# A change to a kernel

A Trainium2 kernel in raw Bass. Each change is traced through the code before it is run; then its result is given, and at the end why.

## The inputs

From the reference program:

~~~python
kernel_name = 'mk_adaln_d1_jaxref_r4_08cac4'
~~~

The reference program's inputs, by name, type and shape:

~~~text
L0_attn_X: float32 [2, 2048, 512]
L0_attn_S_n: float32 [2, 512]
L0_attn_W_Q: float32 [512, 512]
L0_attn_hh_b: float32 [512]
L0_attn_gn_weight: float32 [512]
L0_attn_gn_bias: float32 [512]
L0_ffn_lut: float32 [16]
L0_ffn_gate_idx: int32 [1376, 512]
L0_ffn_up_idx: int32 [1376, 512]
L0_ffn_down_idx: int32 [512, 1376]
L0_c: float32 [2, 512]
L0_wmod: float32 [512, 3072]
~~~

## The kernel

This version passes the check below. Parts that the changes do not touch are left out, as marked.

~~~python
from contextlib import ExitStack, contextmanager
import numpy as np
import concourse.bass as bass
from concourse import mybir
F32 = mybir.dt.float32
F16 = mybir.dt.float16
I32 = mybir.dt.int32
ALU = mybir.AluOpType
ACT = mybir.ActivationFunctionType
AX = mybir.AxisListType.X
RMAX = bass.bass_isa.ReduceOp.max
P = 128
BATCH, T, C = 2, 2048, 512
BLK = 512
A = BLK // P
K = C // P
NB = T // BLK
# ... lines 18 to 21 left out
ROPE = 64
S = 2
# ... lines 24 to 28 left out
SA, CA, GA, SB, CB, GB = range(6)
NCH = 3 * J
AHEAD = 4
SUMMED = AHEAD * NB + 6
# ... lines 33 to 35 left out
class Steps:
    def __init__(self, eng, sem):
        self.eng, self.sem, self.base, self.n = eng, sem, 0, 0
    def mark(self, ins):
        ins.then_inc(self.sem, 1)
        self.n += 1
    def wait(self):
        self.eng.wait_ge(self.sem, self.base + self.n)
# ... lines 44 to 54 left out
def reach(eng, sem, value):
    if not isinstance(value, int) or value > 0:
        eng.wait_ge(sem, value)
def build(nc, x, wq, hh_b, gn_w, gn_b, lut, idx, c_t, wmod, cos, sin, out):
    x2_dram = nc.dram_tensor("x2_dram", (BATCH, NB, P, A * C), F32, kind="Internal").ap()
    bias_dram = nc.dram_tensor("bias_dram", (BATCH, P, K * C), F32, kind="Internal").ap()
    x_toks = x.rearrange("b (m a p) n -> b m p a n", p=P, a=A)
    x2_rows = x2_dram.rearrange("b m p (q n) -> b m p q n", q=A)
    out_rows = out.rearrange("b (m p q) n -> b m p q n", p=P, q=A)
    with ExitStack() as ctx:
        def sb(name, shape, dt):
            return ctx.enter_context(nc.sbuf_tensor(name, shape, dt))
        def sem(name):
            return ctx.enter_context(nc.semaphore(name))
# ... lines 69 to 72 left out
        mod_w = [w_all[:, at * BLK:at * BLK + 2 * K * C].bitcast(F32).rearrange("p (k n) -> p k n", k=K)
# ... lines 74 to 76 left out
        h2 = [sb(f"h2_{h}", [P, S, K, BLK], F16) for h in range(2)]
        work = sb("work", [P, 2 * A * C], F32)
        H = work[:, 0:A * C].rearrange("p (a n) -> p a n", a=A)
        hq_all = work[:, A * C:2 * A * C].bitcast(F16)
        hq = [hq_all[:, h * K * BLK:(h + 1) * K * BLK].rearrange("p (k n) -> p k n", k=K) for h in range(2)]
        R = [sb(f"R{i}", [P, A * C], F32) for i in range(2)]
        xa = sb("xa", [P, A, C], F32)
        h32 = sb("h32", [P, 2, BLK], F32)
        sq = sb("sq", [P, 2, BLK], F32)
        WQ = [sb(f"WQ{h}", [P, K, C], F16) for h in range(2)]
        cosT = sb("cosT", [P, T // P * (ROPE // 2)], F32)
        sinT = sb("sinT", [P, T // P * (ROPE // 2)], F32)
        hhS = sb("hhS", [P, C], F32)
        gaB = sb("gaB", [P, BATCH, C], F32)
        gbB = sb("gbB", [P, BATCH, C], F32)
# ... lines 92 to 94 left out
        gnw = sb("gnw", [P, K], F32)
# ... lines 96 to 105 left out
        mv = sb("mv", [P, A, 2], F32)
        ls = sb("ls", [P, 5, A], F32)
        gs = sb("gs", [P, 4, A * GRP], F32)
        col = sb("col", [P, 16], F32)
        hd = sb("hd", [P, S, BLK], F32)
        ps = ctx.enter_context(nc.psum_tensor("ps", [P, 8 * BLK], F32))
        def bank(i):
            return ps[:, i * BLK:(i + 1) * BLK]
        GU, TB, QY = (0, 1, 2, 3), (4, 5), (6, 7)
        def part(t, i):
            return t[:, i * BLK:(i + 1) * BLK]
        onehot = [hid[i][:, 0:LUT * BLK].rearrange("p (v h n) -> p v h n", v=V, h=2) for i in range(2)]
        idx_sum = [hid[i][:, LUT * BLK:(LUT + 4) * BLK].bitcast(I32).rearrange("p (h n) -> p h n", h=2)
# ... lines 119 to 124 stand in the diff
        pairs = [[part(work, g) for g in range(8)], [part(R[g // 4], g % 4) for g in range(8)]]
        (c_wqmax, c_wqall, c_sq, c_isq, c_s, c_is, c_sh, c_kappa, c_kappa2, c_e, c_tmp) = \
            (col[:, i:i + 1] for i in range(11))
        def idx_loaded(w, par):
            if isinstance(w, int) and w < SUMMED:
                return 16 * (w - par) + 32
            return 8 * (w - par) + 16 + 8 * SUMMED
        x_in = sem("x_in"); x_in_h = sem("x_in_h"); rows_in = [sem("rows_in0"), sem("rows_in1")]
# ... lines 133 to 139 stand in the diff
        vec_ready = sem("vec_ready"); row_ready = sem("row_ready")
        wq_max = sem("wq_max"); wq_ready = sem("wq_ready")
        ln_stats = sem("ln_stats"); xn_ready = sem("xn_ready"); xt_ready = sem("xt_ready")
        h32_ready = sem("h32_ready"); hi_ready = sem("hi_ready"); lo_ready = sem("lo_ready")
        q_ready = sem("q_ready"); q_taken = sem("q_taken"); pre_tanh = sem("pre_tanh"); tanh_ready = sem("tanh_ready")
        centered = sem("centered"); squared = sem("squared"); sq_summed = sem("sq_summed")
        g_ready = sem("g_ready"); gt_ready = sem("gt_ready"); x2_ready = sem("x2_ready")
        lut_split = sem("lut_split"); esel_ready = sem("esel_ready"); diag_ready = sem("diag_ready")
        idx_used = sem("idx_used"); idx16_ready = sem("idx16_ready")
        onehot_ready = sem("onehot_ready"); w_sum = sem("w_sum")
        bias_rows_ready = sem("bias_rows_ready"); bias_out = sem("bias_out"); rows_added = [sem("rows_added0"), sem("rows_added1")]
        bit_ready = sem("bit_ready"); w_hi = sem("w_hi"); pool_pairs = sem("pool_pairs")
        pairs_ready = sem("pairs_ready"); w_built = sem("w_built")
        gu_ready = sem("gu_ready"); silu_ready = sem("silu_ready"); hd_ready = sem("hd_ready")
        hid_hi_ready = sem("hid_hi_ready"); hid_ready = sem("hid_ready")
        y_ready = sem("y_ready"); o_ready = sem("o_ready")
        block = ctx.enter_context(nc.Block())
        SELECT_AFTER = [u * 7 // 4 for u in range(NCH - SUMMED)]
        LN_A = [0, 1, 2, 3, 8, 9, 10, 11]
        LN_B = [4, 5, 6, 7, 12, 13, 14, 15]
        R_A = [0, 1, 2, 3, 6, 7, 8, 9]
# ... lines 161 to 169 stand in the diff
                    for d in range(2):
                        sp.dma_start(idx_sum[par][d * HALF:(d + 1) * HALF],
                                     idx[w].rearrange("(h p) n -> p h n", h=2)).then_inc(idx_in[par], 16)
                else:
                    reach(sp, idx_used, w - 1 - SUMMED)
                    sp.dma_start(idx_sel[par], idx[w] if isinstance(w, int) else
                                 idx[bass.ds(w, 1)].squeeze(0)).then_inc(idx_in[par], 16)
            def load_rows(r, src):
                sp.dma_start(R[r].rearrange("p (q n) -> p q n", q=A), src).then_inc(rows_in[r], 16)
            def rows_of_block(b, q):
                return x.rearrange("b (m p q) n -> b q p m n", p=P, q=A)[b, q]
            def x2_of_block(b, q):
                return x2_dram.rearrange("b m p (q n) -> b q p m n", q=A)[b, q]
            sp.dma_start(cT[:], c_t).then_inc(const_in, 16)
            sp.dma_start(lutS[:], lut.partition_broadcast(P)).then_inc(const_in, 16)
            sp.dma_start(hhS[:], hh_b.partition_broadcast(P)).then_inc(const_in, 16)
            sp.dma_start(gnw[:], gn_w).then_inc(const_in, 16)
            sp.dma_start(gnb[:], gn_b).then_inc(const_in, 16)
            wq_f32 = hid[0][:, 0:2 * K * C].bitcast(F32).rearrange("p (k n) -> p k n", k=K)
            mod_v = wmod.rearrange("(k p) (s n) -> s p k n", p=P, s=6)
            def load_mod(s):
                sp.dma_start(mod_w[s], mod_v[s]).then_inc(mod_in[s], 16)
            load_mod(SA)
            sp.dma_start(wq_f32, wq.rearrange("(k p) n -> p k n", p=P)).then_inc(wq_in, 16)
            load_mod(CA)
            load_x(x_toks[0, 0], 0)
            load_idx(0, 0)
            load_idx(1, 1)
            load_mod(GA)
            sp.dma_start(cosT[:], cos).then_inc(rope_in, 16)
            sp.dma_start(sinT[:], sin).then_inc(rope_in, 16)
            load_rows(0, rows_of_block(0, 0))
            for s in (SB, CB, GB):
                load_mod(s)
            for w in range(2, AHEAD):
                load_idx(w, w % 2)
            def store_bias(b):
                sp.wait_ge(bias_rows_ready, b + 1)
                sp.dma_start(bias_dram[b], bias_rows[b]).then_inc(bias_out, 16)
            for q in range(NB):
                if q == 0:
                    store_bias(0)
                if q + 1 < NB:
                    load_x(x_toks[0, q + 1], q + 1)
                    reach(sp, x2_out, 16 * q)
                    load_rows((q + 1) % 2, rows_of_block(0, q + 1))
                last = q == NB - 1
                for w in range(AHEAD * (q + 1), AHEAD * (q + 2) - last):
# ... lines 218 to 238 stand in the diff
            with sp.Fori(SUMMED // 2 + 1, NCH // 2) as i:
                for par in range(2):
                    load_idx(2 * i + par, par)
            load_idx(NCH - 1, 0)
            def load_ffn_block(blk):
                load_x(x2_rows[blk // NB, blk % NB], LN_B[blk])
            def out_rows_of(g, s, first):
                blk = g * S + s
                with sp.Fori(first, first + A // 2) as q:
                    sp.wait_ge(o_ready, blk * A + q + 1)
                    sp.dma_start(out_rows[blk // NB, blk % NB, :, bass.ds(q, 1), :].squeeze(1),
                                 R[R_D[blk] % 2][:, bass.ds(q * C, C)]).then_inc(y_out[R_D[blk] % 2], 16)
            def down_io(g):
                for s in range(S):
# ... lines 253 to 255 left out
                    if g == 0 and s == 1:
                        load_x(x_toks[1, 0], LN_A[NB])
# ... lines 258 to 260 left out
            def load_down_rows(g, s):
                blk = g * S + s
                if g >= 2:
                    sp.wait_ge(y_out[R_D[blk] % 2], 16 * A * (blk // 2))
                load_rows(R_D[blk] % 2, x2_rows[blk // NB, blk % NB])
            for g in range(G):
                if g == 0:
                    sp.wait_ge(w_built, NCH)
                    load_ffn_block(S)
                if g == 1:
                    for q in range(NB):
                        n = NB + q
                        if q == 0:
                            sp.wait_ge(y_out[R_A[n] % 2], 16 * A)
                            load_rows(R_A[n] % 2, rows_of_block(1, 0))
                        if q + 1 < NB:
                            load_x(x_toks[1, q + 1], LN_A[n] + 1)
                            if q == 0:
                                sp.wait_ge(y_out[R_A[n + 1] % 2], 16 * A)
                            reach(sp, x2_out, 16 * n)
                            load_rows(R_A[n + 1] % 2, rows_of_block(1, q + 1))
                        sp.wait_ge(x2_ready, K * (n + 1))
                        sp.dma_start(x2_of_block(1, q), R[R_A[n] % 2].rearrange("p (q n) -> p q n", q=A)) \
                          .then_inc(x2_out, 16)
                    sp.wait_ge(x2_out, 16 * BATCH * NB)
# ... lines 286 to 289 left out
            for r in range(2):
                sp.wait_ge(y_out[r], 16 * A * BATCH * NB // 2)
        @block.gpsimd
        def _(pool):
# ... lines 294 to 298 left out
            nc.gpsimd.tensor_tensor(esel[:], ident[:, 0:HALF], ident[:, HALF:P], ALU.add).then_inc(esel_ready, 1)
            pool.wait_ge(esel_ready, 1)
            pool.wait_ge(lut_split, 1)
            for h in range(2):
                for v_ in range(V):
                    ins = nc.gpsimd.tensor_scalar(diag[:, v_, h * HALF:(h + 1) * HALF], esel[:],
                                                  lutQ[:, h, v_:v_ + 1], None, ALU.mult)
# ... lines 306 to 312 left out
            def some_pairs(w, par):
                pool.wait_ge(bit_ready, w - SUMMED + 1)
                pool.wait_ge(w_built, w - 1)
                for g in range(POOL_PAIRS):
                    ins = nc.gpsimd.tensor_scalar(pairs[par][g], bit[par], lutD[:, g:g + 1],
                                                  lutS[:, 2 * g:2 * g + 1], ALU.mult, ALU.add)
                ins.then_inc(pool_pairs, 1)
            def table_lo(w, par):
                pool.wait_ge(w_hi, w - SUMMED + 1)
                hi, lo = (W[h][:, bass.ds(w * BLK, BLK)] for h in range(2))
                nc.gpsimd.tensor_tensor(lo, pairs[par][0], hi, ALU.subtract).then_inc(w_built, 1)
            def add_bias_rows(n, b):
                r = R_A[n] % 2
                pool.wait_ge(rows_in[r], 16 * (R_A[n] // 2 + 1))
                pool.wait_ge(bias_out, 16 * (b + 1))
                nc.gpsimd.dma_start(R[r][:], bias_dram[b], accum_op=ALU.add).then_inc(rows_added[r], 16)
            split_lo(0, hq[0], hq[1])
            for q in range(NB - 1):
                add_bias_rows(q, 0)
                split_lo(q + 1, hq[0], hq[1])
# ... lines 333 to 338 stand in the diff
                at = u * BLK
                pool.wait_ge(hid_hi_ready, u + 1)
                nc.gpsimd.tensor_tensor(hid[1][:, at:at + BLK], hd[:, u % S], hid[0][:, at:at + BLK],
                                        ALU.subtract).then_inc(hid_ready, 1)
                if u in SELECT_AFTER and w + 1 < NCH:
                    some_pairs(w + 1, (w + 1) % 2)
                if u in SELECT_AFTER:
                    table_lo(w, w % 2)
                    w += 1
            for g in range(G):
                if g == 1:
                    split_lo(LN_A[NB], hq[0], hq[1])
                    for n in range(NB, 2 * NB):
# ... lines 352 to 354 left out
                if g + 1 < G:
                    for s in range(S):
                        split_lo(LN_B[(g + 1) * S + s], h2[0][:, s], h2[1][:, s])
        @block.scalar
        def _(act):
            def norm(m, x_=xa):
                act.wait_ge(ln_stats, m + 1)
                for a in range(A):
                    ins = nc.scalar.activation(x_[:, a], x_[:, a], ACT.Identity,
                                               bias=ls[:, 3, a:a + 1], scale=ls[:, 2, a:a + 1])
                ins.then_inc(xn_ready, 1)
            def affine(m, scale, shift, b, dest, dest_free, banks=TB, halves=(0, 1)):
                for k2 in (2 * h for h in halves):
                    for k in (k2, k2 + 1):
                        act.wait_ge(xt_ready, K * m + k + 1)
                        reach(act, lo_ready, K * m + max(k - 1, 0))
                        nc.scalar.activation(h32[:, k % 2], bank(banks[k % len(banks)]), ACT.Identity,
                                             bias=vec[:, shift, k, b:b + 1], scale=vec[:, scale, k, b:b + 1]) \
                          .then_inc(h32_ready, 1)
                    for k in (k2, k2 + 1):
                        act.wait_ge(h32_ready, K * m + k + 1)
                        if k == 0:
                            dest_free()
                        nc.scalar.activation(dest[:, k], h32[:, k % 2], ACT.Copy).then_inc(hi_ready, 1)
            def tanh(n, a):
                act.wait_ge(pre_tanh, A * n + a + 1)
                nc.scalar.activation(H[:, a], H[:, a], ACT.Tanh, scale=c_isq).then_inc(tanh_ready, 1)
            def square(n, a):
                act.wait_ge(centered, A * n + a + 1)
                reach(act, sq_summed, A * n + max(a - 1, 0))
                nc.scalar.activation(sq[:, a % 2], H[:, a], ACT.Square).then_inc(squared, 1)
            def silu(g, j, s):
                u = (g * J + j) * S + s
                act.wait_ge(gu_ready, u + 1)
                reach(act, hd_ready, u - 1)
                nc.scalar.activation(sg[:, s], bank(GU[2 * s]), ACT.Silu, scale=c_is).then_inc(silu_ready, 1)
# ... lines 391 to 395 left out
            def half_idx(w, par):
                reach(act, onehot_ready, w - 1)
                act.wait_ge(idx_in[par], (w - par) * 16 + 32)
                nc.scalar.activation(idx16[par], idx_sum[par], ACT.Identity, bias=shift[:]).then_inc(idx16_ready, 1)
            def summed_out(w, par):
                act.wait_ge(w_sum, w + 1)
                for half in range(2):
                    rows = slice(half * HALF, (half + 1) * HALF)
                    for h in range(2):
                        ins = nc.scalar.activation(W[h][rows, bass.ds(w * BLK, BLK)],
                                                   bank(GU[2 * par + half])[h * HALF:(h + 1) * HALF], ACT.Copy)
                ins.then_inc(w_built, 1)
            def pair_tables(w, par):
                act.wait_ge(bit_ready, w - SUMMED + 1)
# ... lines 410 to 416 left out
            def make_bias(b):
                for k in range(K):
                    ins = nc.scalar.activation(bias_rows[b][:, k * C:(k + 1) * C], gaB[:, b], ACT.Copy,
# ... lines 420 to 422 left out
            half_idx(0, 0)
            half_idx(1, 1)
            norm(0)
            act.wait_ge(vec_ready, 1)
            affine(0, CA, SA, 0, hq[0], lambda: None)
            act.wait_ge(row_ready, 1)
            make_bias(0)
            half_idx(2, 0)
            def attn_block(q, last):
                w = AHEAD * q
                tanh(q, 0)
                half_idx(w + 3, 1)
                tanh(q, 1); square(q, 0); tanh(q, 2); square(q, 1)
                if not last:
                    norm(q + 1)
                tanh(q, 3)
                summed_out(w, 0)
                square(q, 2); square(q, 3)
                if not last:
                    half_idx(w + 4, 0)
                summed_out(w + 1, 1)
                if not last:
                    affine(q + 1, CA, SA, 0, hq[0], lambda: act.wait_ge(q_ready, A * q + A))
                    half_idx(w + 5, 1)
# ... lines 447 to 476 stand in the diff
            for u in range(S * J):
                hid_hi(0, u // S, u % S)
                if u + 1 < S * J:
                    silu(0, (u + 1) // S, (u + 1) % S)
                if u in SELECT_AFTER and w < NCH:
                    pair_tables(w, w % 2)
                    w += 1
            def gate_units(g, first, end):
                with act.Fori(first, end) as j:
                    for s in range(S):
                        silu(g, j, s)
                        hid_hi(g, j, s)
            for g in range(G):
                if g == 1:
                    norm(LN_A[NB])
                    gate_units(g, 0, 1)
                    affine(LN_A[NB], CA, SA, 1, hq[0], lambda: None)
# ... lines 494 to 498 left out
                    def attn_block(q, last):
                        n, m = NB + q, LN_A[NB] + q
                        tanh(n, 0); tanh(n, 1); square(n, 0); tanh(n, 2); square(n, 1)
                        if not last:
                            norm(m + 1)
# ... lines 504 to 507 left out
                        for h in range(2):
                            if not last:
                                affine(m + 1, CA, SA, 1, hq[0], lambda: act.wait_ge(q_ready, A * n + A), halves=(h,))
# ... lines 511 to 521 left out
                if g + 1 < G:
                    for s in range(S):
                        blk = (g + 1) * S + s
                        norm(LN_B[blk])
                        affine(LN_B[blk], CB, SB, blk // NB, h2[0][:, s], lambda: None, GU)
        @block.vector
        def _(dve):
            steps = Steps(dve, dstep)
            step = steps.step
            v = nc.vector
            def alone():
                v.memset(col[:, 15:16], 0.0)
            def rsqrt(x_, t_, y_, masks_par=None):
                steps.mark(v.tensor_scalar(y_.bitcast(I32), x_.bitcast(I32), -0.5, RSQRT_SEED, ALU.mult, ALU.add))
                for i in range(9):
                    if masks_par is not None and i < V:
                        entry_mask(masks_par, i)
                    steps.wait()
                    if i % 3 == 0:
                        ins = v.tensor_tensor(t_, y_, y_, ALU.mult)
                    elif i % 3 == 1:
                        ins = v.scalar_tensor_tensor(t_, t_, -0.5, x_, ALU.mult, ALU.mult)
                    else:
# ... lines 545 to 551 stand in the diff
                else:
                    dve.wait_ge(x_in_h, 16)
                for a in range(A):
                    ins = v.bn_stats(st[:, a], x_[:, a])
                step(ins)
                alone()
                for a in range(A):
                    ins = v.bn_aggr(mv[:, a], st[:, a])
# ... lines 560 to 566 stand in the diff
                reach(dve, pre_tanh, A * n + a)
                dve.wait_ge(q_ready, A * n + a + 1)
                Q = bank(QY[a % 2])
                half = ROPE // 2
                at = (q * A + a) * half
                cs, sn = cosT[:, bass.ds(at, half)], sinT[:, bass.ds(at, half)]
                Qr = Q[:, 0:ROPE].rearrange("p (i e) -> p e i", e=2)
                rot2 = gs2[:, 0:ROPE].rearrange("p (i e) -> p e i", e=2)
                tmp2 = gs2[:, ROPE:2 * ROPE].rearrange("p (i e) -> p e i", e=2)
                both = lambda t: t.unsqueeze(1).broadcast_to((P, 2, half))
                v.tensor_tensor(rot2, Qr, both(cs), ALU.mult)
                step(v.tensor_tensor(tmp2, Qr, both(sn), ALU.mult))
                v.tensor_tensor(rot2[:, 0], rot2[:, 0], tmp2[:, 1], ALU.subtract)
                step(v.tensor_tensor(rot2[:, 1], rot2[:, 1], tmp2[:, 0], ALU.add))
                v.scalar_tensor_tensor(H[:, a, ROPE:], Q[:, ROPE:], 0.0, hhS[:, ROPE:], ALU.max, ALU.add) \
                 .then_inc(q_taken, 1)
                v.scalar_tensor_tensor(H[:, a, 0:ROPE], gs2[:, 0:ROPE], 0.0, hhS[:, 0:ROPE],
                                       ALU.max, ALU.add).then_inc(pre_tanh, 1)
            def center(n, a):
                dve.wait_ge(tanh_ready, A * n + a + 1)
                Hg = H[:, a].rearrange("p (g e) -> p g e", e=GSZ)
                sums = gs[:, 0, a * GRP:(a + 1) * GRP]
                step(v.tensor_reduce(sums, Hg, axis=AX, op=ALU.add))
                v.scalar_tensor_tensor(Hg, sums.unsqueeze(2).broadcast_to((P, GRP, GSZ)), -1.0 / GSZ, Hg,
                                       ALU.mult, ALU.add) \
                 .then_inc(centered, 1)
            def sum_squares(n, a):
                dve.wait_ge(squared, A * n + a + 1)
                v.tensor_reduce(gs[:, 1, a * GRP:(a + 1) * GRP], sq[:, a % 2].rearrange("p (g e) -> p g e", e=GSZ),
                                axis=AX, op=ALU.add).then_inc(sq_summed, 1)
            def group_scale(n, b, masks_par=None):
                dve.wait_ge(sq_summed, A * n + A)
                step(v.tensor_scalar(gs[:, 1], gs[:, 1], 1.0 / GSZ, EPS, ALU.mult, ALU.add))
                rsqrt(gs[:, 1], gs[:, 2], gs[:, 3], masks_par)
                r = gs[:, 3].rearrange("p (a g) -> p a g", a=A)
                ga = vec[:, GA, :, b].unsqueeze(2).broadcast_to((P, A, GRP))
                step(v.tensor_tensor(r, r, ga, ALU.mult))
# ... lines 604 to 615 stand in the diff
                for v_ in range(V):
                    entry_mask(par, v_)
            def masks_free(w):
                reach(dve, w_sum, w - 1)
                dve.wait_ge(idx16_ready, w + 1)
            def entry_mask(par, v_):
                ins = v.tensor_scalar(onehot[par][:, v_], idx16[par], float(v_), None, ALU.is_equal)
                if v_ == V - 1:
                    ins.then_inc(onehot_ready, 1)
            def low_bit(w, par):
                dve.wait_ge(idx_in[par], idx_loaded(w, par))
                v.tensor_scalar(bit[par], idx_sel[par], 1, None, ALU.bitwise_and).then_inc(bit_ready, 1)
            def build_chunk(w, par, more=True):
                for i in range(3):
# ... lines 630 to 633 left out
                dve.wait_ge(idx_used, w - SUMMED + 1)
                dve.wait_ge(pairs_ready, w - SUMMED + 1)
                dve.wait_ge(pool_pairs, w - SUMMED + 1)
# ... lines 637 to 642 left out
                v.tensor_scalar(W[0][:, bass.ds(w * BLK, BLK)], g[0], 1.0, None, ALU.mult).then_inc(w_hi, 1)
            def hidden(g, j, s):
                u = (g * J + j) * S + s
                reach(dve, hid_ready, u - 1)
                dve.wait_ge(silu_ready, u + 1)
                v.scalar_tensor_tensor(hd[:, s], bank(GU[2 * s + 1]), c_kappa, sg[:, s], ALU.mult, ALU.mult) \
# ... lines 649 to 654 left out
            def down_out(g, s, q, b, par):
# ... lines 656 to 658 left out
                step(v.scalar_tensor_tensor(hd[:, par], bank(QY[par]), c_kappa2, gbB[:, b], ALU.mult, ALU.mult))
                Rq = R[r][:, bass.ds(q * C, C)]
                v.tensor_tensor(Rq, hd[:, par], Rq, ALU.add).then_inc(o_ready, 1)
            dve.wait_ge(const_in, 80)
            gs2 = gs[:, 2]
            def magnitude(dst, src):
                step(v.tensor_scalar(dst.bitcast(I32), src.bitcast(I32), 0x7FFFFFFF, None, ALU.bitwise_and))
            def exponent(dst, src, lowest, highest):
                step(v.tensor_scalar(dst.bitcast(I32), src.bitcast(I32), 0x7F800000, None, ALU.bitwise_and))
                step(v.tensor_scalar(dst.bitcast(I32), dst.bitcast(I32), lowest * EXP1, highest * EXP1,
                                     ALU.max, ALU.min))
            def field(dst, src, times, plus):
                step(v.tensor_scalar(dst.bitcast(I32), src.bitcast(I32), float(times), plus * EXP1,
                                     ALU.mult, ALU.add))
# ... lines 673 to 680 left out
            step(v.tensor_tensor(c_kappa, c_is, c_sh, ALU.mult))
            step(v.tensor_tensor(c_kappa2, c_is, c_tmp, ALU.mult))
            step(v.tensor_scalar(lutS[:], lutS[:], c_s, None, ALU.mult))
            lp = lutS.rearrange("p (g e) -> p e g", e=2)
            v.tensor_tensor(lutD[:], lp[:, 1], lp[:, 0], ALU.subtract)
            step(v.tensor_scalar(lut16[:], lutS[:], 1.0, None, ALU.mult))
            step(v.tensor_scalar(lutH[:, 0], lut16[:], 1.0, None, ALU.mult))
# ... lines 688 to 692 left out
            wq_f32 = hid[0][:, 0:2 * K * C].bitcast(F32)
            wq_s = hid[1][:, 0:2 * K * C].bitcast(F32)
# ... lines 695 to 697 left out
            stats(0)
# ... lines 699 to 702 left out
            v.tensor_scalar(hhS[:], hhS[:], c_sq, None, ALU.mult)
            step(v.tensor_scalar(wq_s, wq_f32, c_sq, None, ALU.mult))
            step(v.tensor_scalar(WQ[0].rearrange("p k n -> p (k n)"), wq_s, 1.0, None, ALU.mult))
            v.tensor_tensor(WQ[1].rearrange("p k n -> p (k n)"), wq_s, WQ[0].rearrange("p k n -> p (k n)"),
                            ALU.subtract).then_inc(wq_ready, 1)
            vps = bank(QY[1])[:, 0:5 * K * BATCH].rearrange("p (s k b) -> p s k b", s=5, k=K)
            gate_ps = bank(GU[3])[:, 0:5 * K * BATCH].rearrange("p (s k b) -> p s k b", s=5, k=K)
            def gate_of(dst, src, tmp, tmp2):
                v.tensor_scalar(tmp, src, 0.0, 2.0, ALU.is_ge, ALU.mult)
                magnitude(tmp2, src)
                step(v.tensor_scalar(tmp2, tmp2, 0.25, None, ALU.max))
                return v.scalar_tensor_tensor(dst, tmp, 1.0, tmp2, ALU.subtract, ALU.mult)
            dve.wait_ge(vec_mm, 1)
            v.tensor_copy(vec[:, SA], vps[:, SA])
            v.tensor_scalar(vec[:, CA], vps[:, CA], 1.0, None, ALU.add).then_inc(vec_ready, 1)
            dve.wait_ge(rope_in, 32)
            def gates_of_attn():
# ... lines 720 to 723 left out
                for b in range(BATCH):
                    dve.wait_ge(row_mm, b + 1)
                    step(gate_of(gaB[:, b], bank(GU[b]), hd[:, 0], hd[:, 1]))
                    ins = v.memset(col[:, 14:15], 0.0)
                ins.then_inc(row_ready, 1)
            masks(0, 0)
            gates_of_attn()
            def scales_of_ffn():
                dve.wait_ge(vec_mm, 3)
                v.tensor_copy(vec[:, SB], vps[:, SB])
                v.tensor_scalar(vec[:, CB], vps[:, CB], 1.0, None, ALU.add).then_inc(vec_ready, 1)
            def attn_block(q, half, last):
                w = AHEAD * q
                masks(w + 1, 1)
                rope_relu(q, q, 0); rope_relu(q, q, 1); center(q, 0); rope_relu(q, q, 2); center(q, 1)
                if not last:
                    stats(q + 1)
                rope_relu(q, q, 3)
                sum_squares(q, 0); center(q, 2); sum_squares(q, 1); center(q, 3)
                if not last:
                    masks(w + 2, 0)
                sum_squares(q, 2); sum_squares(q, 3)
                if last:
                    group_scale(q, 0)
                    masks(w + 2, 0)
                else:
                    masks_free(w + 3)
                    group_scale(q, 0, 1)
# ... lines 752 to 771 stand in the diff
            low_bit(SUMMED, SUMMED % 2)
            w = SUMMED
            for u in range(S * J):
                hidden(0, u // S, u % S)
                if u in SELECT_AFTER:
                    build_chunk(w, w % 2, w + 1 < NCH)
                    w += 1
            dve.wait_ge(w_built, NCH)
            for h in range(2):
                ins = v.memset(W[h][F_LAST:P, (NCH - 1) * BLK:], 0.0)
            ins.then_inc(w_built, 1)
            def gate_units(g, first, end):
                with steps.loop(first, end, 0) as j:
# ... lines 785 to 787 left out
            for g in range(G):
                b = g * S // NB
                if g == 1:
                    stats(LN_A[NB])
# ... lines 792 to 796 left out
                    def attn_block(q, half, last):
                        n, m = NB + q, LN_A[NB] + q
                        rope_relu(n, q, 0); rope_relu(n, q, 1); center(n, 0); rope_relu(n, q, 2); center(n, 1)
                        if not last:
                            stats(m + 1)
# ... lines 802 to 809 left out
                        residual(n, half)
# ... lines 811 to 816 left out
                for s in range(S):
                    blk, nxt = g * S + s, (g + 1) * S + s
                    if g + 1 < G:
                        stats(LN_B[nxt])
# ... lines 821 to 826 left out
        def _(pe):
            def transpose_x(m, a_blocks, x_=xa, banks=TB):
                pe.wait_ge(xn_ready, m + 1)
                for k in range(K):
                    if k == 0:
                        reach(pe, h32_ready, K * m)
                        reach(pe, x2_ready, K * a_blocks)
                    if k >= len(banks):
                        pe.wait_ge(h32_ready, K * m + k - 1)
                    for a in range(A):
                        ins = nc.tensor.transpose(bank(banks[k % len(banks)])[:, a * P:(a + 1) * P],
                                                  x_[:, a, k * P:(k + 1) * P], ident[:])
                    ins.then_inc(xt_ready, 1)
            def project(n, m, y_before):
                pe.wait_ge(lo_ready, K * (m + 1))
                reach(pe, o_ready, y_before)
                for a in range(A):
                    reach(pe, q_taken, A * n + max(a - 1, 0))
                    for k in range(K):
                        for i, (wp, hp) in enumerate(SPLIT):
                            ins = nc.tensor.matmul(bank(QY[a % 2]), hq[hp][:, k, a * P:(a + 1) * P], WQ[wp][:, k],
                                                   start=(k == 0 and i == 0), stop=(k == K - 1 and i == 2))
                    ins.then_inc(q_ready, 1)
            def transpose_g(n, m):
                pe.wait_ge(g_ready, n + 1)
                pe.wait_ge(h32_ready, K * (m + 1))
                for k in range(K):
                    if k >= 2:
                        pe.wait_ge(x2_ready, K * n + k - 1)
                    for a in range(A):
                        ins = nc.tensor.transpose(bank(TB[k % 2])[:, a * P:(a + 1) * P],
                                                  H[:, a, k * P:(k + 1) * P], ident[:])
                    ins.then_inc(gt_ready, 1)
            def sum_chunk(w, par, first=False):
                pe.wait_ge(onehot_ready, w + 1)
                reach(pe, w_built, w if first else w - 1)
                for half in range(2):
                    for v_ in range(V):
                        ins = nc.tensor.matmul(bank(GU[2 * par + half]), diag[:, v_], onehot[par][:, v_, half],
                                               start=v_ == 0, stop=v_ == V - 1)
                ins.then_inc(w_sum, 1)
            def gate_up(g, j, s):
                u = (g * J + j) * S + s
                reach(pe, hd_ready, u - 1)
                for t in range(2):
                    for k in range(K):
                        for i, (wp, hp) in enumerate(SPLIT):
                            at = (2 * j + t) * BLK + k * P
                            ins = nc.tensor.matmul(bank(GU[2 * s + t]), W[wp][:, bass.ds(at, P)], h2[hp][:, s, k],
                                                   start=(k == 0 and i == 0), stop=(k == K - 1 and i == 2))
                ins.then_inc(gu_ready, 1)
            def down(g, s, q, par, first=False):
                d = (g * S + s) * A + q
                reach(pe, o_ready, d - 1 if g or s or par else d)
                for j in range(J):
                    if first and j == J - 1:
                        pe.wait_ge(hid_ready, (g + 1) * J * S - S + s + 1)
                    for i, (wp, hp) in enumerate(SPLIT):
                        at = (j * S + s) * BLK + q * P
                        w_at = (2 * J + j) * BLK
                        ins = nc.tensor.matmul(bank(QY[par]), hid[hp][:, bass.ds(at, P)], W[wp][:, w_at:w_at + BLK],
                                               start=(j == 0 and i == 0), stop=(j == J - 1 and i == 2))
                ins.then_inc(y_ready, 1)
            def mod_vec(sections, to=QY[1]):
                if sections[0] == SB:
                    pe.wait_ge(q_taken, A * (NB - 1))
                for s in sections:
                    pe.wait_ge(mod_in[s], 16)
                    for kb in range(K):
                        at = (s * K + kb) * BATCH
                        for k in range(K):
                            ins = nc.tensor.matmul(bank(to)[:, at:at + BATCH], mod_w[s][:, k, kb * P:(kb + 1) * P],
                                                   cT[:, k], start=k == 0, stop=k == K - 1)
                ins.then_inc(vec_mm, 1)
            def mod_row(s, banks):
                if banks is QY:
                    pe.wait_ge(q_taken, A * NB)
                pe.wait_ge(mod_in[s], 16)
                for b in range(BATCH):
                    for k in range(K):
                        ins = nc.tensor.matmul(bank(banks[b]), cT[:, k, b:b + 1].broadcast_to((P, P)),
# ... lines 908 to 914 left out
            mod_row(GA, GU)
            pe.wait_ge(wq_ready, 1)
            pe.wait_ge(diag_ready, 1)
            def attn_block(q, last=False, scales=False):
                w = AHEAD * q
                project(q, q, 0)
                sum_chunk(w, 0, True)
                sum_chunk(w + 1, 1)
                if last:
                    mod_row(GB, QY)
                    transpose_g(q, q)
                else:
                    transpose_x(q + 1, q)
# ... lines 928 to 935 stand in the diff
                attn_block(q)
            attn_block(NB - 2, scales=True)
# ... lines 938 to 950 stand in the diff
                    for s in range(S):
                        pe.wait_ge(lo_ready, K * (LN_B[s] + 1))
                        gate_up(g, 0, s)
                    with pe.Fori(1, J) as j:
                        pe.wait_ge(w_built, 2 * j + 2)
                        for s in range(S):
                            gate_up(g, j, s)
                    pe.wait_ge(w_built, NCH + 1)
                else:
                    pe.wait_ge(lo_ready, K * (LN_B[S * g + 1] + 1))
                if g == 1:
                    gate_up(g, 0, 0)
                    gate_up(g, 0, 1)
# ... lines 964 to 966 left out
                    def attn_block(q, last):
# ... lines 968 to 971 left out
                        if not last:
# ... lines 973 to 975 left out
                        transpose_g(n, m if last else m + 1)
# ... lines 977 to 986 left out
                for s in range(S):
                    down(g, s, 0, 0, True)
                    down(g, s, 1, 1)
                    if g + 1 < G:
                        pe.wait_ge(hd_ready, (g + 1) * J * S)
                        transpose_x(LN_B[(g + 1) * S + s], NB if g < 1 else 2 * NB, banks=GU)
# ... lines 993 to 1010 left out
def kernel(**inputs):
# ... lines 1012 to 1022 left out
    out = nc.dram_tensor("out_dram", (BATCH, T, C), F32, kind="ExternalOutput").ap()
# ... lines 1024 to 1026 left out
~~~

## The check

Each version is built for the chip and then run in the instruction-level simulator with its race detector on. The run must end, and the outputs must be finite and agree with the reference within bounds. A version can fail by a data race, a semaphore race, a deadlock, NaN or inf, wrong values, a read of memory that it has not written, or a refusal by the build. The simulator fills memory that was never written with NaN and refuses most reads of bytes that still belong to an earlier tile.

## Change 1, to the kernel above

~~~diff
--- before.py
+++ after.py
@@ -119,6 +119,7 @@
                    for i in range(2)]
         idx16 = [hid[i][:, (LUT + 4) * BLK:(LUT + 6) * BLK].rearrange("p (h n) -> p h n", h=2) for i in range(2)]
         bias_rows = [h2[b].rearrange("p s k n -> p (s k n)").bitcast(F32) for b in range(BATCH)]
+        xb = R[0].rearrange("p (a n) -> p a n", a=A)
         idx_sel = [h32[:, i].bitcast(I32) for i in range(2)]
         bit = [sq[:, i].bitcast(I32) for i in range(2)]
         mask = [xa[:, i].bitcast(I32) for i in range(3)]
@@ -133,7 +134,7 @@
         wq_in = sem("wq_in"); const_in = sem("const_in"); rope_in = sem("rope_in")
         mod_in = [sem(f"mod_in{s}") for s in range(6)]
         idx_in = [sem("idx_in0"), sem("idx_in1")]
-        x2_out = sem("x2_out"); x2_rest = sem("x2_rest"); y_out = [sem("y_out0"), sem("y_out1")]
+        x2_out = sem("x2_out"); x2_next = sem("x2_next"); x2_rest = sem("x2_rest"); y_out = [sem("y_out0"), sem("y_out1")]
         id_zero = sem("id_zero"); id_ready = sem("id_ready"); wq_all = sem("wq_all")
         dstep = sem("dstep")
         silu_c = sem("silu_c"); vec_mm = sem("vec_mm"); row_mm = sem("row_mm")
@@ -161,9 +162,14 @@
         R_D = [4, 5, 10, 11, 12, 13, 14, 15]
         @block.sync
         def _(sp):
-            def load_x(src, m, tile=xa):
-                reach(sp, xt_ready, K * m if tile is xa else 0)
-                sp.dma_start(tile[:], src).then_inc(x_in if tile is xa else x_in_h, 16)
+            def load_x(src, m):
+                reach(sp, xt_ready, K * m)
+                sp.dma_start(xa[:], src).then_inc(x_in, 16)
+            def load_early_rows():
+                sp.wait_ge(xt_ready, K * NB)
+                sp.wait_ge(x2_out, 16 * (NB - 1))
+                sp.dma_start(xa[:, 0:A - 1], x2_rows[0, 0][:, 0:A - 1]).then_inc(x_in, 16)
+                sp.dma_start(xb[:, 0:A - 1], x2_rows[0, 1][:, 0:A - 1]).then_inc(x_in_h, 16)
             def load_idx(w, par):
                 if isinstance(w, int) and w < SUMMED:
                     reach(sp, idx16_ready, w - 1)
@@ -218,21 +224,21 @@
                     load_idx(w, w % 2)
                 if last:
                     store_bias(1)
+                    load_early_rows()
                 if not last:
                     sp.wait_ge(x2_ready, K * (q + 1))
                     sp.dma_start(x2_of_block(0, q), R[q % 2].rearrange("p (q n) -> p q n", q=A)).then_inc(x2_out, 16)
                 else:
                     for k in range(K):
                         sp.wait_ge(x2_ready, K * q + k + 1)
-                        sp.dma_start(x2_rows[0, k][:, q], R[q % 2][:, k * C:(k + 1) * C]) \
-                          .then_inc(x2_rest if k else x2_out, 16)
+                        src, done = ((xa[:, A - 1], x2_out), (xb[:, A - 1], x2_next))[k] if k < 2 else \
+                            (R[q % 2][:, k * C:(k + 1) * C], x2_rest)
+                        sp.dma_start(x2_rows[0, k][:, q], src).then_inc(done, 16)
+            for w in range(AHEAD * (NB + 1) - 1, SUMMED):
+                load_idx(w, w % 2)
             sp.wait_ge(x2_out, 16 * NB)
-            load_x(x2_rows[0, 0], LN_B[0])
-            load_idx(AHEAD * (NB + 1) - 1, 1)
-            sp.wait_ge(x2_rest, 16 * (K - 1))
-            load_x(x2_rows[0, 1], LN_B[1], H)
-            for w in range(AHEAD * (NB + 1), SUMMED):
-                load_idx(w, w % 2)
+            sp.wait_ge(x2_next, 16)
+            sp.wait_ge(x2_rest, 16 * (K - 2))
             sp.wait_ge(lo_ready, K * (LN_B[1] + 1))
             for w in (SUMMED, SUMMED + 1):
                 load_idx(w, w % 2)
@@ -333,6 +339,8 @@
             add_bias_rows(NB - 1, 0)
             split_lo(LN_B[0], h2[0][:, 0], h2[1][:, 0])
             split_lo(LN_B[1], h2[0][:, 1], h2[1][:, 1])
+            pool.wait_ge(gt_ready, K * NB)
+            pool.wait_ge(x2_rest, 16 * (K - 2))
             some_pairs(SUMMED, SUMMED % 2)
             w = SUMMED
             for u in range(S * J):
@@ -447,30 +455,34 @@
                 else:
                     half_idx(w + 4, 0)
                 summed_out(w + 2, 0)
-                if last:
-                    half_idx(w + 5, 1)
-                summed_out(w + 3, 1)
-                half_idx(w + 6, 0)
+                if not last:
+                    summed_out(w + 3, 1)
+                    half_idx(w + 6, 0)
             with act.Fori(0, NB - 1) as q:
                 attn_block(q, False)
             make_bias(1)
             attn_block(NB - 1, True)
             act.wait_ge(bias_out, 16 * BATCH)
             w = AHEAD * NB
+            half_idx(w + 1, 1)
+            act.wait_ge(x2_out, 16 * NB)
+            norm(LN_B[0])
+            summed_out(w - 1, 1)
+            half_idx(w + 2, 0)
+            act.wait_ge(vec_ready, 2)
+            affine(LN_B[0], CB, SB, 0, h2[0][:, 0], lambda: None)
+            act.wait_ge(x2_next, 16)
+            norm(LN_B[1], xb)
             half_idx(w + 3, 1)
             summed_out(w, 0)
+            summed_out(w + 1, 1)
             half_idx(w + 4, 0)
-            summed_out(w + 1, 1)
+            affine(LN_B[1], CB, SB, 0, h2[0][:, 1], lambda: None)
             half_idx(w + 5, 1)
-            act.wait_ge(vec_ready, 2)
-            summed_out(w + 2, 0)
-            norm(LN_B[0])
-            affine(LN_B[0], CB, SB, 0, h2[0][:, 0], lambda: None)
-            norm(LN_B[1], H)
-            for h in range(2):
-                affine(LN_B[1], CB, SB, 0, h2[0][:, 1], lambda: None, halves=(h,))
-                summed_out(w + 3 + h, 1 - h)
-            summed_out(w + 5, 1)
+            for i in range(2, 6):
+                summed_out(w + i, i % 2)
+            act.wait_ge(gt_ready, K * NB)
+            act.wait_ge(x2_rest, 16 * (K - 2))
             silu(0, 0, 0)
             pair_tables(SUMMED, SUMMED % 2)
             w = SUMMED + 1
@@ -545,7 +557,7 @@
                         ins = v.scalar_tensor_tensor(y_, t_, 1.5, y_, ALU.add, ALU.mult)
                     steps.mark(ins)
                 steps.wait()
-            def stats(m, x_=xa):
+            def stats(m, x_=xa, masks_par=None):
                 if x_ is xa:
                     late = not isinstance(m, int) or m > LN_B[1]
                     dve.wait_ge(x_in, 16 * m + (0 if late else 16))
@@ -560,7 +572,7 @@
                 step(ins)
                 reach(dve, xn_ready, m)
                 step(v.tensor_scalar(ls[:, 0], mv[:, :, 1], EPS, None, ALU.add))
-                rsqrt(ls[:, 0], ls[:, 1], ls[:, 2])
+                rsqrt(ls[:, 0], ls[:, 1], ls[:, 2], masks_par)
                 v.scalar_tensor_tensor(ls[:, 3], mv[:, :, 0], -1.0, ls[:, 2], ALU.mult, ALU.mult) \
                  .then_inc(ln_stats, 1)
             def rope_relu(n, q, a):
@@ -604,12 +616,12 @@
                 Hg = H.rearrange("p a (g e) -> p (a g) e", e=GSZ)
                 v.tensor_tensor(Hg, Hg, gs[:, 3].unsqueeze(2).broadcast_to((P, A * GRP, GSZ)), ALU.mult) \
                  .then_inc(g_ready, 1)
-            def residual(n, r):
+            def residual(n, r, to=()):
                 dve.wait_ge(rows_added[r], 16 * (n // 2 + 1))
                 for k in range(K):
                     Rk = R[r][:, k * C:(k + 1) * C]
                     dve.wait_ge(gt_ready, K * n + k + 1)
-                    v.scalar_tensor_tensor(Rk, bank(TB[k % 2]), gnw[:, k:k + 1], Rk, ALU.mult, ALU.add) \
+                    v.scalar_tensor_tensor(to[k] if k < len(to) else Rk, bank(TB[k % 2]), gnw[:, k:k + 1], Rk, ALU.mult, ALU.add) \
                      .then_inc(x2_ready, 1)
             def masks(w, par):
                 masks_free(w)
@@ -752,20 +764,20 @@
                     masks(w + 4, 0)
                 if q == NB - 2:
                     scales_of_ffn()
-                residual(q, half)
                 if last:
-                    masks(w + 3, 1)
-                    masks(w + 4, 0)
+                    dve.wait_ge(xt_ready, K * NB)
+                    dve.wait_ge(x2_out, 16 * (NB - 1))
+                residual(q, half, (xa[:, A - 1], xb[:, A - 1]) if last else ())
             for q in range(NB):
                 attn_block(q, q % 2, q == NB - 1)
             w = AHEAD * NB
-            masks(w + 1, 1)
-            masks(w + 2, 0)
-            stats(LN_B[0])
-            masks(w + 3, 1)
-            stats(LN_B[1], H)
-            masks(w + 4, 0)
-            masks(w + 5, 1)
+            dve.wait_ge(x2_ready, K * NB)
+            masks_free(w - 1)
+            stats(LN_B[0], xa, 1)
+            masks_free(w)
+            stats(LN_B[1], xb, 0)
+            for i in range(1, 6):
+                masks(w + i, i % 2)
             for b in range(BATCH):
                 dve.wait_ge(row_mm, BATCH + b + 1)
                 step(gate_of(gbB[:, b], bank(QY[b]), hd[:, 0], hd[:, 1]))
@@ -928,8 +940,8 @@
                 sum_chunk(w + 2, 0)
                 if scales:
                     mod_vec((SB, CB))
-                sum_chunk(w + 3, 1)
                 if not last:
+                    sum_chunk(w + 3, 1)
                     transpose_g(q, q + 1)
             pe.wait_ge(row_ready, 1)
             with pe.Fori(0, NB - 2) as q:
@@ -938,13 +950,13 @@
             pe.wait_ge(vec_ready, 2)
             attn_block(NB - 1, last=True)
             w = AHEAD * NB
-            for i in range(3):
+            sum_chunk(w - 1, 1)
+            transpose_x(LN_B[0], NB)
+            sum_chunk(w, 0)
+            sum_chunk(w + 1, 1)
+            transpose_x(LN_B[1], NB, xb)
+            for i in range(2, 6):
                 sum_chunk(w + i, i % 2)
-            transpose_x(LN_B[0], NB)
-            sum_chunk(w + 3, 1)
-            transpose_x(LN_B[1], NB, H)
-            sum_chunk(w + 4, 0)
-            sum_chunk(w + 5, 1)
             pe.wait_ge(w_built, SUMMED)
             for g in range(G):
                 if g == 0:
~~~

### Trace

1. The diff, in order:
 - New view `xb` over `R[0]`; new semaphore `x2_next`.
 - SP: `load_x` loses its tile argument. `load_early_rows` fills slots 0..2 of `xa` and `xb`. The last block stores k=0,1 from slot 3 of `xa`/`xb`, on `x2_out`/`x2_next`. Index loads 19..21 and the waits are reordered.
 - Pool: two waits before `some_pairs`.
 - ACT: half_idx, summed_out, norm and affine reordered for chunks 15..21; `xb` replaces `H`.
 - DVE: `stats` can interleave masks; `residual` can redirect outputs; the masks are reordered.
 - PE: chunk 15 leaves the last block; transposes sit among the chunks.

2. Constants: NB=K=A=4, AHEAD=4, SUMMED=22, `LN_B[0]`=4, `LN_B[1]`=5. `load_x` callers in print pass two arguments. Loads 0..3 bring `x_in` to 64; the early load brings 80. `stats(4)` waits 16*4+16=80. `x_in_h` gets one 16 and `stats(5, xb)` waits 16. Later loads m=6,7,8 give 96, 112, 128, which match the `late` form 16*m. The counts agree.

3. Is `xa` free when slots 0..2 are loaded and slot 3 is written? Both SP and DVE wait `xt_ready` 16, the end of PE's transposes of block 3. Those follow ACT's norm(3) and DVE's stats(3). Slots 0..2 and slot 3 are disjoint bytes, so DMA and DVE do not meet. Closed.

4. Is `R[0]` free? Blocks 0 and 2 use it. Block 2's store reads it and posts the third `x2_out`; SP and DVE both wait 48. Pool's accumulating DMA for block 2 precedes that residual through `rows_added`. The next printed row load into `R[0]` is `load_down_rows(0,0)`, at R_D[0]=4, in the FFN phase. The wait of 48 is met only when all three stores are full, because the fourth is issued after `x2_ready` 13, after DVE's own wait of 48. No early fill is possible.

5. Is the data right? `x2_of_block(0,q)` writes x2_dram[0, m, p, q] for all m, so x2_rows[0,0] and [0,1] hold slots 0..2 after three stores. That DRAM read is issued after 48, as the Trainium skill's DMA page demands for a dependent DMA. Slot 3 comes from `residual`: Rk for k is row block m=k, and `to[0]`, `to[1]` are slot 3 of m=0 and m=1. Shapes are [P,512] fp32, as the old output. SP stores the same bytes to x2_rows[0,k][:,3], and k=2,3 still come from R[1]. The unwritten k=0,1 parts of R[1] are not stored in this block. Correct.

6. Does norm overwrite slot 3 while the store reads it? ACT does `act.wait_ge(x2_out, 16 * NB)` before `norm(LN_B[0])`, and `x2_next` 16 before `norm(LN_B[1], xb)`. DVE's read in `stats` follows `dve.wait_ge(x2_ready, K * NB)`, so the same-engine read after write, which the VectorE page says the pipeline does not protect, is covered. Closed.

7. SP progress in q=3. Loads are 16, 17, 18. `load_idx(18)` needs `idx16_ready` 17, so half_idx(16), which needs `onehot_ready` 15, so masks(14) after group_scale(3). masks(14) needs w_sum 13 (chunk 12) and idx16 15. None needs the early rows. Then store_bias(1) needs make_bias(1), which ACT runs before its last block. Then the early rows, then the stores. DVE's residual needs only 48, `xt_ready` 16, rows_added and gt_ready. No cycle.

8. DVE masks against ACT and PE by hand. `masks_free(w)`: w_sum ≥ w-1, idx16_ready ≥ w+1; `half_idx(w)`: onehot ≥ w-1.
 - DVE order: 13, 14, residual, 15 in stats(4), 16 in stats(5), 17..21.
 - ACT: half 15, 16, summed 14, half 17, norm4, summed 15, half 18, affine4, norm5, half 19, summed 16, 17, half 20, affine5, half 21, summed 18..21.
 - PE: 14, 15, tx4, 16, 17, tx5, 18..21.
 half 17 needs onehot 16, from stats(4), whose mask needs w_sum 14 and idx16 16: present. norm4 needs ln_stats 5, met by that stats. summed 15 needs sum 15: onehot 16, w_built 14: present. half 18 needs onehot 17, from mask 16 in stats(5): w_sum 15, idx16 17, xn_ready 5, and norm4 is earlier on ACT. Fine.

9. Continuing: affine4 needs tx4, which needs xn_ready 5, h32_ready 16, x2_ready 16; PE reaches it after sum 15. half 19 needs mask 17: w_sum 16 (chunk 15), idx16 18. Sum 16 needs onehot 17, w_built 15 (summed 14). Sum 17 needs onehot 18, w_built 16 (summed 15). So summed 16 and 17 finish. half 20 needs mask 18: w_sum 17, idx16 19. tx5 needs xn_ready 6 and h32_ready 20, both earlier on ACT. half 21 needs mask 19: w_sum 18, idx16 20. Sum 18 needs w_built 17. The tail to 21 repeats this pattern. No deadlock.

10. Index loads: SP's 19, 20, 21 wait idx16 18, 19, 20, so half 17, 18, 19. Each half needs only its own load, issued before. idx_in[1] for 17 is 16*16+32=288, nine loads of 32. Each idx_sum slot is overwritten after its half_idx. Closed.

11. GU, onehot and idx16 reuse: sum w waits w_built w-1, so chunk w-2 has left its two banks; masks(w) waits w_sum w-1, so onehot of w-2 was read; half_idx(w) waits onehot w-1. Interleaved masks keep `masks_free` in front: `masks_free(w - 1)` with parity 1 for 15, `masks_free(w)` with parity 0 for 16. `masks_par=0` is tested against None, so it counts. The nine rsqrt iterations serve group_scale's masks in the same manner; V's definition is left out.

12. TB banks: tx4 starts after x2_ready 16, so DVE has read the residual's banks. tx5 starts after h32_ready 20. No two engines share a bank there. h2 destinations alias bias_rows; ACT's wait for bias_out 32 stays ahead.

13. Pair tables: pairs[0] is `work` (H, hq), used by chunk 22. H's last reader is now transpose_g(3); Pool and ACT wait gt_ready 16. pairs[1] is R: chunk 23 writes R[0] and R[1]. R[1]'s stores are covered by x2_rest 32, two DMAs. R[0]'s store is covered by ACT's x2_next wait, seen by Pool through hi_ready. PE's xb reads precede affine5's last activations, hence hi_ready 24 as well. Closed.

14. Weighing: no fault was met. The riskiest new access is the in-place norm of `xa` and `xb` while slot 3 goes to DRAM; ACT's waits on `x2_out` 64 and `x2_next` 16 close it. The residual risk is in unprinted lines. The forecast is a pass.

Verdict before the run: it passes the check (chance of passing: 85 in 100).

### Result

The version failed with a semaphore race.

~~~text
SemaphoreRace: SP (I-170) increments semaphore 114:idx_in1 from 352 to 368 and is not ordered after Activation (I-1264)'s wait for it >= 352, which can be met by SP (I-163) (incremented it to 336), SP (I-164) (incremented it to 352) and also by SP (I-164) (incremented it to 352) and this update: on hardware the wait may pass after either.
~~~

## Trying a fix

The message names `idx_in1`. Chunk 21 is the eleventh odd load, so its two DMAs, I-163 and I-164, bring the count to 336 and 352. `half_idx(21, 1)` waits for 20*16+32 = 352. I-170 is `load_idx(23, 1)`, whose increment reaches 368. For 23, `idx_used` is asked for 0, so only SP's `lo_ready` 24 stands before it. The change moved `half_idx(w + 5, 1)` behind `affine(LN_B[1], ...)` on ACT, so `lo_ready` 24 no longer proves that this wait has passed. Nor does SP wait for load 21 to land. Step 10 closed the index loads without load 23. A repair must order load 23 after the wait: `idx16_ready` 22 does so and keeps the new ACT order. Load 22 is already safe, since `half_idx(20)` precedes that affine.

~~~diff
--- before.py
+++ after.py
@@ -241,4 +241,5 @@
             sp.wait_ge(x2_rest, 16 * (K - 2))
             sp.wait_ge(lo_ready, K * (LN_B[1] + 1))
+            sp.wait_ge(idx16_ready, SUMMED)
             for w in (SUMMED, SUMMED + 1):
                 load_idx(w, w % 2)
~~~

`idx16_ready` reaches 22 only when the activation of `half_idx(21)` completes, so load 23 comes after its wait for 352. No deadlock is added: that activation needs load 21, already issued by SP, and mask 19, which needs neither load 22 nor load 23. No count or space changes. A second fault behind the first, likely in left-out lines, is the remaining risk; the printed reuses of `xa`, `R` and `work` recount clean. Chance of passing: 86 in 100.

The patched version passed the check.

The pass confirms that ordering load 23 after `half_idx(21, 1)` removes the race; the patched version was not run on a chip. It cures the fault and keeps the change's ACT order. The wait also stands before load 22, which the reported race does not ask for. So the pass does not test the try's claim that load 22 was already safe; that claim rests on `split_lo`, whose body is left out. The try's "only SP's `lo_ready` 24 stands before it" is too narrow: `x2_out`, `x2_next` and `x2_rest` are waited for too, but none follows `half_idx(21, 1)`. Its "must order load 23 after the wait" is too strict: a wait on SP for `idx_in[1]` to reach 352 would order load 23 after the counted increments, which is enough.

## Why change 1 failed

A wait for at least a count tolerates an uncounted increment ordered after the wait, or after the increments that it counts. The Trainium skill's DMA page gives the reason: a later in-flight DMA's engine completions can fill an earlier wait's count, so ACT could read stale indices on a chip (not run). Before the change, `half_idx(w + 5, 1)` stood before both affines, so `lo_ready` 24 showed it passed.

The trace in hindsight. Step 10 went wrong. It reads "Index loads: SP's 19, 20, 21 wait idx16 18, 19, 20" and closes there, testing buffer overwriting and stopping at 21. It did not ask what orders the next increments of the same semaphores, `for w in (SUMMED, SUMMED + 1)`, after the waits for chunks 20 and 21.

Step 8 had listed half 21 after affine5 in ACT's order, correctly, and step 1 noted that half_idx was reordered. Setting that order beside `sp.wait_ge(lo_ready, K * (LN_B[1] + 1))` shows the gap.

Step 4 did apply the early-fill test to `x2_out`; the same test was owed to `idx_in`. Step 14 inherits the error: "no fault was met" rests on step 10, and the risk did not lie in unprinted lines, since the load, its guarding wait and the moved `half_idx` are all printed.

To carry over. When a change moves a semaphore wait later on one engine, check each increment of the same semaphore that the wait does not count: it must still be ordered after the moved wait, or after the increments which that wait counts, even if its DMA fills another buffer.
